# A change to a kernel

A Trainium2 kernel in raw Bass. Each change is traced through the code before it is run; then its result is given, and at the end why.

## The inputs

The reference program's inputs, by name, type and shape:

~~~text
L0_attn_x: float32 [8, 512, 128]
L0_ffn_gate_weight: float32 [64, 128]
L0_ffn_e_bias: float32 [64]
L0_ffn_w1: float32 [64, 64, 128]
L0_ffn_w2: float32 [64, 128, 64]
L0_ffn_w3: float32 [64, 64, 128]
L0_ffn_shared_gate: float32 [128, 128]
L0_ffn_shared_up: float32 [128, 128]
L0_ffn_shared_down: float32 [128, 128]
~~~

## The kernel

This version passes the check below. Parts that the changes do not touch are left out, as marked.

~~~python
from contextlib import ExitStack
import concourse.bass as bass
from concourse import mybir
ALU = mybir.AluOpType
ACT = mybir.ActivationFunctionType
AX = mybir.AxisListType
F32 = mybir.dt.float32
BF16 = mybir.dt.bfloat16
I32 = mybir.dt.int32
U32 = mybir.dt.uint32
P = 128
BATCHES, TOKENS, DIM = 8, 512, 128
HEADS = 16
HD = DIM // HEADS
TILES = TOKENS // P
# ... lines 16 to 20 left out
EXPERTS, TOP, GROUPS, TOP_GROUPS = 64, 8, 8, 4
# ... lines 22 to 24 left out
FF = 64
SCALE = 2.5
NORM_EPS = 1e-5
ALL_TOKENS = BATCHES * TOKENS
REC = DIM + EXPERTS + 1
W_COL, TOK_COL = DIM, DIM + EXPERTS
SUMS = 4
ACC_ROWS = ALL_TOKENS + CAP
# ... lines 33 to 47 stand in the diff
PHASES = {"prologue": PREP_JOBS, "first": PREP_JOBS, "mid": list(SLOT_OF), "last": POST_JOBS, "epilogue": POST_JOBS}
RUNS = {"prologue": 1, "first": 1, "mid": BATCHES - 2, "last": 1, "epilogue": 1}
PREP_STEPS = ["high", "rest", "middle", "low", "square", "norms", "largest",
# ... lines 51 to 62 stand in the diff
    with ExitStack() as ctx:
        def sb(name, shape, dt=F32):
            return ctx.enter_context(nc.sbuf_tensor(name, shape, dt))
        def psum(name, shape, dt=F32):
            return ctx.enter_context(nc.psum_tensor(name, shape, dt))
        def sem(name):
            return ctx.enter_context(nc.semaphore(name))
        records = nc.dram_tensor("records", (SLOTS, REC), F32, kind="Internal").ap()
        sums = [nc.dram_tensor(f"sums{j}", (ACC_ROWS, DIM), F32, kind="Internal").ap() for j in range(SUMS)]
# ... lines 72 to 80 left out
        token = sb("token", [P, TILES])
# ... lines 82 to 88 left out
        w2n = sb("w2n", [P, EXPERTS, FF])
        X = sb("X", [P, BATCHES * TILES * DIM])
        V = sb("V", [P, TILES, HEADS, VCOLS])
        centred = sb("centred", [P, 3, TILES * DIM])
# ... lines 93 to 96 left out
        slow_flag = sb("slow_flag", [P, BATCHES], I32)
        neg_small = sb("neg_small", [P, 1])
        shift = sb("shift", [P, BATCHES])
        AK = sb("AK", [P, TILES, HEADS, HEAD_ROWS], BF16)
        AQ = sb("AQ", [P, TILES, HEADS, HEAD_ROWS], BF16)
        LR = sb("LR", [P, HEADS // 2, 2, TOKENS], BF16)
        E = sb("E", [P, 2, QUAD, 2, TOKENS])
        OT = sb("OT", [P, TOKENS])
        rden = sb("rden", [P, TILES, QUAD])
        O = sb("O", [P, TILES, DIM])
# ... lines 107 to 111 left out
        rstd0 = sb("rstd0", [P, TILES])
# ... lines 113 to 115 left out
        x1 = sb("x1", [P, TILES, DIM])
        x1T = sb("x1T", [P, TOKENS])
        eg = sb("eg", [P, TOKENS])
        sg = sb("sg", [P, TOKENS])
        hT = sb("hT", [P, TOKENS])
        el = sb("el", [P, TILES * EXPERTS])
        scores = sb("scores", [P, TILES * EXPERTS])
        sfc = sb("sfc", [P, TILES * EXPERTS])
        hi4 = sb("hi4", [P, 32, 4])
        lo4 = sb("lo4", [P, 32, 4])
        hi2 = sb("hi2", [P, 32, 2])
        t2 = sb("t2", [P, 32, 2])
        u2 = sb("u2", [P, 32, 2])
        lo2 = sb("lo2", [P, 32, 2])
        hi1 = sb("hi1", [P, 32])
        t1 = sb("t1", [P, 32])
        u1 = sb("u1", [P, 32])
# ... lines 133 to 141 left out
        mask = sb("mask", [P, TILES * EXPERTS])
        mask_b = sb("mask_b", [P, TILES, EXPERTS], BF16)
        wsel = sb("wsel", [P, TILES * EXPERTS])
        wsum = sb("wsum", [P, TILES])
        count = sb("count", [P, EXPERTS])
        pos = sb("pos", [P, TILES * EXPERTS])
# ... lines 148 to 151 left out
        rec = sb("rec", [P, TILES, REC])
# ... lines 153 to 157 left out
        eh = X[:, 4 * GROUP_OF * REC:4 * GROUP_OF * REC + 2 * GROUP_OF * FF].rearrange(
            "p (s i f) -> p s i f", s=2, i=GROUP_OF)
        xeT = free_f32[:, 0:2 * GROUP_OF * CAP].rearrange("p (s c) -> p s c", s=2)
        h = free_f32[:, 8 * CAP:8 * CAP + 8 * FF].rearrange("p (s f) -> p s f", s=2)
        ehT = free_f32[:, 8 * CAP + 8 * FF:12 * CAP + 8 * FF].rearrange("p (s c) -> p s c", s=2)
        ye = centred[:, 0:2, :].rearrange("p s (i d) -> p s i d", i=GROUP_OF)
        weight = sb("weight", [P, 4, GROUP_OF])
        number = sb("number", [P, 4, GROUP_OF])
        target = sb("target", [P, 2, GROUP_OF], U32)
        last_y = [O, x1]
# ... lines 168 to 174 left out
        S = psum("S", [P, 4, 512])
        PV = [psum(f"PV{o}", [P, 512]) for o in range(2)]
        M = [psum(f"M{o}", [P, 512]) for o in range(2)]
        Mb = [m[:, :].bitcast(BF16) for m in M]
# ... lines 179 to 183 left out
        small_ready = sem("small_ready")
# ... lines 185 to 187 left out
        written = [sem(f"written{o}") for o in range(2)]
        read = [sem(f"read{o}") for o in range(2)]
# ... lines 190 to 200 left out
        row_scored = sem("row_scored")
        row_read = sem("row_read")
        row_parts = sem("row_parts")
        post = sem("post")
# ... lines 205 to 210 stand in the diff
        x_turned = sem("x_turned")
        x_copied = sem("x_copied")
# ... lines 213 to 218 stand in the diff
        weighted = sem("weighted")
        taken = sem("taken")
        added = [sem(f"added{j}") for j in range(SUMS)]
        parts_loaded = [sem(f"parts_loaded{j}") for j in range(2)]
# ... lines 223 to 228 left out
        def wait(eng, s, value):
            if isinstance(value, int):
                if value > 0:
                    eng.wait_ge(s, value)
            else:
                eng.wait_ge(s, value)
                eng.sem_inc(carrier, 1)
        def jobs_before(phase, b, bank):
            n = 0
            for name, jobs in PHASES.items():
                here = sum(BANK[j] == bank for j in jobs)
# ... lines 240 to 242 left out
        def job(phase, b, name):
            bank = BANK[name]
            here = [j for j in PHASES[phase] if BANK[j] == bank]
            return bank, jobs_before(phase, b, bank) + here.index(name)
        epilogue_end = [jobs_before("epilogue", 0, o) + sum(BANK[j] == o for j in POST_JOBS) for o in range(2)]
        def prep_at(q, step):
            return q * len(PREP_STEPS) + PREP_STEPS.index(step) + 1
        def post_at(p, step):
            return p * len(POST_STEPS) + POST_STEPS.index(step) + 1
        def act_post_at(p, step):
            return p * len(ACT_POST_STEPS) + ACT_POST_STEPS.index(step) + 1
# ... lines 254 to 257 left out
        def tokens_of(t, q, i=0, n=TILES):
            return t[:, bass.ds(q * TILES * DIM + i * DIM, n * DIM)]
        def iterations(eng, body):
            body("first", 0)
            with eng.Fori(1, BATCHES - 1) as b:
# ... lines 263 to 266 left out
        def _(sp):
# ... lines 268 to 280 left out
            sp.wait_ge(small_ready, 3)
# ... lines 282 to 287 left out
            sp.dma_start(w13[0:FF, :, :], w1.rearrange("e f h -> f e h")).then_inc(weights_loaded, 16)
            sp.dma_start(w13[FF:P, :, :], w3.rearrange("e f h -> f e h")).then_inc(weights_loaded, 16)
            sp.dma_start(w2n[:, :, :], w2.rearrange("e h f -> h e f")).then_inc(weights_loaded, 16)
            sp.wait_ge(scattered, 16 * BATCHES * TILES * TOP)
# ... lines 292 to 305 left out
            for j in range(SUMS):
                sp.wait_ge(added[j], 16 * STEPS)
# ... lines 308 to 320 left out
            with sp.Fori(0, BATCHES // 2 - 1) as r:
# ... lines 322 to 324 left out
            for u in range(2):
                store(BATCHES - 2 + u, u)
            for u in range(2):
                sp.wait_ge(stored[u], 16 * BATCHES // 2)
        @block.gpsimd
        def _(pool):
            def fill(t, value):
                nc.gpsimd.memset(t, value).then_inc(setup, 1)
            fill(mean_w[:, :], 1.0 / TOKENS)
# ... lines 334 to 344 left out
            fill(blank[:, 0:TOK_COL], 0.0)
# ... lines 346 to 356 left out
            nc.gpsimd.memset(AK[:, :, :, ROWS:ROWS + PARTS], 1.0).then_inc(constants, 1)
            def reduce_all(q):
                wait(pool, prep, prep_at(q, "largest"))
# ... lines 360 to 365 stand in the diff
                        pool.indirect_dma_start(
                            records, bass.IndirectOffsetOnAxis(ap=index[:, i * TOP + k:i * TOP + k + 1], axis=0),
                            rec[:, i, :], None, bounds_check=SLOTS - 1, oob_is_err=False).then_inc(scattered, 16)
                wait(pool, scattered, 16 * TILES * TOP * (p + 1))
                pool.sem_inc(record_free, 1)
            def batch(phase, b):
                if phase != "last":
                    reduce_all(b + 1)
                if phase != "first":
# ... lines 375 to 381 stand in the diff
            def add_rows(s, u):
                wait(pool, weighted, s + 1)
                for j in range(SUMS):
                    if not isinstance(s, int) or s >= 1:
                        wait(pool, added[j], 16 * s)
                    pool.indirect_dma_start(
                        sums[j], bass.IndirectOffsetOnAxis(ap=target[:, u, j:j + 1], axis=0),
                        ye[:, u, j, :], None, bounds_check=ACC_ROWS - 1, oob_is_err=True,
                        compute_op=ALU.add).then_inc(added[j], 16)
            for s in range(2):
                add_rows(s, s)
            with pool.Fori(1, STEPS // 2) as r:
# ... lines 394 to 396 left out
        def _(pe):
            def begin(phase, b, name):
                bank, n = job(phase, b, name)
                wait(pe, read[bank], n)
                return bank
            def mean(phase, b, q):
                wait(pe, x_loaded, 16 * (q + 1))
                m = begin(phase, b, "mean")
                for i in range(TILES):
                    mm = pe.matmul(M[m][:, 0:DIM], mean_w[:, :], tokens_of(X, q, i, 1), start=i == 0, stop=i == TILES - 1)
                mm.then_inc(written[m], 1)
            def turn(phase, b, q, j):
# ... lines 409 to 411 left out
                for side, A in enumerate((AK, AQ)):
                    for i in range(TILES):
                        mm = pe.transpose(Mb[m][:, side * TOKENS + i * P:side * TOKENS + (i + 1) * P],
                                          A[:, i, 2 * j:2 * j + 2, :].rearrange("p a c -> p (a c)"), ident_b[:, :])
                mm.then_inc(written[m], 1)
            def xt(phase, b, p):
                wait(pe, post, post_at(p, "x1_3"))
                m = begin(phase, b, "xt")
                for i in range(TILES):
                    mm = pe.transpose(M[m][:, i * P:(i + 1) * P], x1[:, i, :], ident[:, :])
                mm.then_inc(written[m], 1)
            def xt_copied(phase, b):
                bank, n = job(phase, b, "xt")
                wait(pe, read[bank], n + 1)
            def gate(phase, b, p):
                xt_copied(phase, b)
                m = begin(phase, b, "gate")
                pe.matmul(M[m][:, :], small_T[:, 1, :], x1T[:, :], start=True, stop=True).then_inc(written[m], 1)
            def logits(phase, b, p):
# ... lines 431 to 434 left out
                mm.then_inc(written[m], 1)
            def up(phase, b, p):
                m = begin(phase, b, "up")
                pe.matmul(M[m][:, :], small_T[:, 2, :], x1T[:, :], start=True, stop=True).then_inc(written[m], 1)
            def down(phase, b, p):
                bank, n = job(phase, b, "up")
                wait(pe, read[bank], n + 1)
# ... lines 442 to 445 left out
                mm.then_inc(written[m], 1)
            def positions(phase, b, p):
                wait(pe, post, post_at(p, "maskb"))
# ... lines 449 to 454 left out
                mm.then_inc(written[m], 1)
            def totals(phase, b, p):
# ... lines 457 to 459 left out
                mm.then_inc(written[m], 1)
# ... lines 461 to 497 left out
            def row_maxima(b):
# ... lines 499 to 519 left out
                with pe.Else():
                    pe.sem_inc(row_scored, 24)
            def batch(phase, b):
                for o in range(2):
                    wait(pe, read[o], jobs_before(phase, b, o))
                wait(pe, prep, prep_at(b, "shift"))
                row_maxima(b)
                for slot in range(SLOTS_PER_BATCH):
# ... lines 528 to 532 left out
                    if slot == 0 and phase != "first":
                        turn_quad(b - 1, QUADS - 1)
                    if slot in (6, 10, 14):
                        turn_quad(b, (slot - 6) // 4)
                    for name, at in SLOT_OF.items():
                        if at == slot and name in PHASES[phase]:
# ... lines 539 to 542 left out
            mean("prologue", 0, 0)
# ... lines 544 to 551 left out
            pe.wait_ge(small_ready, 5)
            iterations(pe, batch)
            turn_quad(BATCHES - 1, QUADS - 1)
            for name in POST_JOBS:
                run_job("epilogue", BATCHES, name)
            pe.wait_ge(weights_loaded, 16 * 3)
            for n in range(WEIGHT_JOBS):
                bank = n % 2
                pe.wait_ge(read[bank], epilogue_end[bank] + n // 2)
                for i in range(4):
# ... lines 562 to 566 left out
                    mm = pe.transpose(M[bank][:, i * P:(i + 1) * P], src, ident[:, :])
                mm.then_inc(written[bank], 1)
            def turn_x(s, u):
                if not isinstance(s, int) or s >= 2:
                    wait(pe, x_copied, s - 1)
                wait(pe, slots_loaded, 16 * (s + 1))
                for i in range(GROUP_OF):
                    mm = pe.transpose(S[:, u % 2, i * CAP:(i + 1) * CAP], slots_in[:, u % 4, i * REC:i * REC + DIM],
                                      ident[:, :])
# ... lines 576 to 582 stand in the diff
                                   w13_flat[:, bass.ds((GROUP_OF * s + i) * P, P)], start=True, stop=True)
                mm.then_inc(up_done, 1)
# ... lines 585 to 591 stand in the diff
            def down_step(s, u):
                wait(pe, h_copied, s + 1)
                for r in range(2):
                    mm = pe.matmul(M[u % 2][:, 2 * r * DIM:(2 * r + 2) * DIM], ehT[:, u % 2, r * CAP:(r + 1) * CAP],
                                   w2bd_flat[:, bass.ds((2 * s + r) * 2 * DIM, 2 * DIM)], start=True, stop=True)
# ... lines 597 to 599 left out
            for o in range(2):
                pe.wait_ge(read[o], epilogue_end[o] + WEIGHT_JOBS // 2)
            pe.wait_ge(pv_read, QUADS * BATCHES)
            pe.wait_ge(exp_done, CHUNKS * BATCHES)
            def step(s, u):
                whole = not isinstance(s, int)
                if whole or s < STEPS:
                    turn_x(s, u)
                if whole or 0 <= s - 1 < STEPS:
                    up_step(s - 1, u - 1)
                if whole or 0 <= s - 2 < STEPS:
                    turn_h(s - 2, u - 2)
                if whole or 0 <= s - 3 < STEPS:
                    if whole or s - 3 >= 2:
                        wait(pe, weighted, s - 4)
                    down_step(s - 3, u - 3)
            for s in range(8):
                step(s, s)
            with pe.Fori(2, STEPS // 4) as r:
                for u in range(4):
                    step(4 * r + u, u + 4)
            for s in range(STEPS, STEPS + 3):
                step(s, s)
        @block.scalar
        def _(act):
            def norm_start(p):
                wait(act, post, post_at(p, "moments3"))
# ... lines 627 to 632 stand in the diff
                nc.scalar.activation(eg[:, :], M[bank][:, :], ACT.Exp, scale=-1.0).then_inc(act_post, 1)
            def exp_logits(phase, b, p):
                bank, n = job(phase, b, "logits")
                wait(act, written[bank], n + 1)
                nc.scalar.activation(el[:, :], M[bank][:, 0:TILES * EXPERTS], ACT.Exp, scale=-1.0
                                     ).then_inc(read[bank], 1)
            def copy_quad(b, g):
# ... lines 640 to 642 left out
                nc.scalar.copy(OT[:, :], PV[g % 2][:, :]).then_inc(quad_copied, 1)
            def batch(phase, b):
                wait(act, prep, prep_at(b, "shift"))
                for slot in range(SLOTS_PER_BATCH):
                    u = slot // 2
                    for i in range(2 * (slot % 2), 2 * (slot % 2) + 2):
# ... lines 649 to 651 left out
                        wait(act, scored, b * CHUNKS + n + 1)
                        nc.scalar.activation(E[:, u % 2, i, :, :], S[:, 2 * (n % 2):2 * (n % 2) + 2, :], ACT.Exp,
                                             bias=shift[:, bass.ds(b, 1)]).then_inc(exp_done, 1)
                        if slot == 0 and i == 0 and phase != "first":
# ... lines 656 to 661 stand in the diff
                        nc.scalar.copy(V[:, :, :, 0:HD],
                                       tokens_of(X, b).rearrange("p (i h d) -> p i h d", i=TILES, h=HEADS)
                                       ).then_inc(v_built, 1)
# ... lines 665 to 682 stand in the diff
                    nc.scalar.copy(w13[:, 4 * n:4 * n + 4, :], M[1][:, :].rearrange("p (a c) -> p a c", a=4)
                                   ).then_inc(read[1], 1)
                else:
                    r = 4 * (n - EXPERTS // 4)
                    act.wait_ge(w2_cleared, 1)
                    src = M[1][:, :].rearrange("p (a c) -> p a c", a=4)
                    nc.scalar.copy(w2bd[0:FF, r:r + 4, 0:DIM], src[0:FF, :, :])
                    nc.scalar.copy(w2bd[FF:P, r:r + 4, DIM:2 * DIM], src[FF:P, :, :]).then_inc(read[1], 1)
            def copy_x(s, u):
                wait(act, x_turned, s + 1)
                if not isinstance(s, int) or s >= 2:
                    wait(act, up_done, s - 1)
                nc.scalar.copy(xeT[:, u % 2, :], S[:, u % 2, :]).then_inc(x_copied, 1)
# ... lines 696 to 710 stand in the diff
                for u in range(2):
                    step(2 * r + u, u + 2)
            step(STEPS, STEPS)
            def last_norm(q, u):
                wait(act, summed, sum_at(q, "moments3"))
                nc.scalar.activation(last_log[:, u, :], last_moments[:, u, :, 1], ACT.Ln, bias=eps[:, :]).then_inc(act_fin, 1)
                wait(act, act_fin, 2 * q + 1)
                nc.scalar.activation(last_rstd0[:, u, :], last_log[:, u, :], ACT.Exp, scale=-0.5).then_inc(act_fin, 1)
            with act.Fori(0, BATCHES // 2) as r:
# ... lines 720 to 722 left out
        def _(dve):
            v = nc.vector
            def refine(step, after, ready, moments, rstd0, rstd):
                step("veps", v.tensor_scalar(veps[:, :], moments[:, :, 1], NORM_EPS, None, ALU.add))
                ready()
                step("r2", v.tensor_tensor(r2[:, :], rstd0, rstd0, ALU.mult))
# ... lines 729 to 731 left out
                step("corr", v.tensor_scalar(r2[:, :], r2[:, :], -0.5, 1.5, ALU.mult, ALU.add))
                after("corr")
                step("rstd", v.tensor_tensor(rstd, r2[:, :], rstd0, ALU.mult))
# ... lines 735 to 741 left out
            def leave(b, g):
                src = PV[g % 2][:, :].rearrange("p (i h c) -> p i h c", i=TILES, h=QUAD)
                wait(dve, quad_turned, QUADS * b + g + 1)
                wait(dve, pv_read, QUADS * b + g)
                v.reciprocal(rden[:, :, :], src[:, :, :, HD]).then_inc(pv_recip, 1)
                wait(dve, pv_recip, QUADS * b + g + 1)
                dst = O[:, :, g * QUAD * HD:(g + 1) * QUAD * HD].rearrange("p i (h d) -> p i h d", h=QUAD)
                v.tensor_tensor(dst, src[:, :, :, 0:HD], rden[:, :, :].unsqueeze(3).to_broadcast([P, TILES, QUAD, HD]),
                                ALU.mult).then_inc(pv_read, 1)
            def row_maxima(b):
                flag = dve.value_load(slow_flag[0:1, bass.ds(b, 1)], min_val=0, max_val=1)
                with dve.If(flag > 0):
                    for hd in range(HEADS):
                        wait(dve, row_scored, b * 24 + hd + 1)
                        v.tensor_reduce(row_max[:, hd, :], S[:, :, :], AX.X, ALU.max, negate=True).then_inc(row_read, 1)
# ... lines 757 to 768 left out
                    for q in range(HEADS // 2):
                        wait(dve, row_scored, b * 24 + HEADS + q + 1)
                        v.tensor_copy(LR[:, q, 1, :], Sb[:, 0:TOKENS]).then_inc(row_read, 1)
                    v.memset(AQ[:, :, :, ROWS:ROWS + PARTS], 0.0).then_inc(row_parts, 1)
                with dve.Else():
                    dve.sem_inc(row_read, 24)
                    dve.sem_inc(row_parts, 6)
            def operand(A, lo, hi):
                return A[:, :, :, lo:hi].rearrange("p i h c -> p (i h) c")
            def prep_parts(phase, b, q, step, after):
                bank, n = job(phase, b, "mean")
                wait(dve, written[bank], n + 1)
                wait(dve, x_loaded, 16 * (q + 1))
                v.tensor_tensor(xc[:, :].rearrange("p (i d) -> p i d", i=TILES),
                                tokens_of(X, q).rearrange("p (i d) -> p i d", i=TILES),
                                M[bank][:, 0:DIM].unsqueeze(1).to_broadcast([P, TILES, DIM]),
                                ALU.subtract).then_inc(read[bank], 1)
                wait(dve, read[bank], n + 1)
# ... lines 787 to 795 left out
            def prep_rows(step, after):
                step("square", v.tensor_tensor(square[:, :], xc[:, :], xc[:, :], ALU.mult))
                after("square")
                step("norms", v.tensor_reduce(norms[:, :], square[:, :].rearrange("p (g d) -> p g d", d=HD), AX.X, ALU.add))
# ... lines 800 to 818 left out
            def take_turned(phase, b, j):
                bank, n = job(phase, b, f"lr{j}")
                wait(dve, written[bank], n + 1)
                v.tensor_copy(LR[:, j, :, :].rearrange("p a t -> p (a t)"), Mb[bank]).then_inc(read[bank], 1)
# ... lines 823 to 825 left out
                def step(self, name, ins):
                    assert self.names[self.order] == name, (self.names[self.order], name)
                    self.order += 1
                    ins.then_inc(self.s, 1)
                def after(self, name):
                    wait(dve, self.s, self.base + self.names.index(name) + 1)
            def post_norm(p, t):
                t.step("y", v.tensor_tensor(O[:, :, :].rearrange("p i d -> p (i d)"), O[:, :, :].rearrange("p i d -> p (i d)"),
                                            tokens_of(X, p), ALU.add))
                t.after("y")
                moments_of(t.step, t.after, O, stats, moments)
            def post_x1(p, t):
# ... lines 838 to 868 stand in the diff
                                              ALU.add))
                t.after("sfc")
                s8 = sfc[:, :].rearrange("p (g e) -> p g e", e=PER_GROUP)
                t.step("hi4", v.tensor_tensor(hi4[:, :, :], s8[:, :, 0:4], s8[:, :, 4:8], ALU.max))
                t.step("lo4", v.tensor_tensor(lo4[:, :, :], s8[:, :, 0:4], s8[:, :, 4:8], ALU.min))
                t.after("lo4")
                t.step("hi2", v.tensor_tensor(hi2[:, :, :], hi4[:, :, 0:2], hi4[:, :, 2:4], ALU.max))
                t.step("t2", v.tensor_tensor(t2[:, :, :], hi4[:, :, 0:2], hi4[:, :, 2:4], ALU.min))
                t.step("u2", v.tensor_tensor(u2[:, :, :], lo4[:, :, 0:2], lo4[:, :, 2:4], ALU.max))
                t.after("u2")
                t.step("lo2", v.tensor_tensor(lo2[:, :, :], t2[:, :, :], u2[:, :, :], ALU.max))
                t.step("hi1", v.tensor_tensor(hi1[:, :], hi2[:, :, 0], hi2[:, :, 1], ALU.max))
                t.step("t1", v.tensor_tensor(t1[:, :], hi2[:, :, 0], hi2[:, :, 1], ALU.min))
                t.after("lo2")
                t.step("u1", v.tensor_tensor(u1[:, :], lo2[:, :, 0], lo2[:, :, 1], ALU.max))
                t.after("u1")
                t.step("lo1", v.tensor_tensor(lo1[:, :], t1[:, :], u1[:, :], ALU.max))
                t.after("lo1")
                t.step("gs", v.tensor_tensor(gs[:, :, :].rearrange("p i g -> p (i g)"), hi1[:, :], lo1[:, :], ALU.add))
# ... lines 888 to 899 left out
                t.step("rank", v.tensor_reduce(rank[:, :], gt[:, :, :, :].rearrange("p i a c -> p (i a) c"), AX.X, ALU.add))
                t.after("rank")
                t.step("keep", v.tensor_scalar(keep[:, :], rank[:, :], float(TOP_GROUPS), None, ALU.is_lt))
# ... lines 903 to 906 left out
                t.step("tmp0", v.tensor_scalar(tmp[:, :], tmp[:, :], 0.0, None, ALU.add))
# ... lines 908 to 914 left out
                t.step("mask", v.tensor_tensor(mask[:, :], left[:, :], tmp[:, :], ALU.not_equal))
                t.after("mask")
                t.step("maskb", v.tensor_copy(mask_b[:, :, :].rearrange("p i e -> p (i e)"), mask[:, :]))
            def post_shared_out(phase, b, p):
                bank, n = job(phase, b, "down")
                wait(dve, written[bank], n + 1)
                v.tensor_tensor(tokens_of(Z, p), M[bank][:, :], x1[:, :, :].rearrange("p i d -> p (i d)"), ALU.add
                                ).then_inc(read[bank], 1)
            def post_record(p, t):
                ie = lambda a: a[:, :].rearrange("p (i e) -> p i e", i=TILES)
                t.step("wsel", v.tensor_tensor(wsel[:, :], mask[:, :], scores[:, :], ALU.mult))
                t.after("wsel")
                t.step("wsum", v.tensor_reduce(wsum[:, :], ie(wsel), AX.X, ALU.add))
                t.after("wsum")
                t.step("wsum2", v.tensor_scalar(wsum[:, :], wsum[:, :], 1e-20, 1.0 / SCALE, ALU.add, ALU.mult))
                t.after("wsum2")
                t.step("wrec", v.reciprocal(wsum[:, :], wsum[:, :]))
                t.after("wrec")
# ... lines 933 to 942 stand in the diff
                wait(dve, written[bank], n + 1)
                v.tensor_tensor(ie(pos), M[bank][:, 0:TILES * EXPERTS].rearrange("p (i e) -> p i e", i=TILES),
                                count[:, :].unsqueeze(1).to_broadcast([P, TILES, EXPERTS]), ALU.add).then_inc(read[bank], 1)
                wait(dve, read[bank], n + 1)
                t.step("kept", v.scalar_tensor_tensor(kept[:, :], pos[:, :], float(CAP), mask[:, :], ALU.is_lt, ALU.mult))
                t.step("room", v.tensor_tensor(ie(key), slot_base[:, :].unsqueeze(1).to_broadcast([P, TILES, EXPERTS]),
                                               ie(pos), ALU.subtract))
                t.after("room")
                t.step("key", v.tensor_tensor(key[:, :], key[:, :], kept[:, :], ALU.mult))
                t.after("key")
                for i in range(TILES):
                    t.step(f"slots{i}", v.max(best[:, i, :], ie(key)[:, i, :]))
                t.after("slots3")
                t.step("index", v.tensor_scalar(index[:, :], best[:, :, :].rearrange("p i k -> p (i k)"), -1.0,
                                                float(SLOTS), ALU.mult, ALU.add))
            def post_totals(phase, b, p):
                bank, n = job(phase, b, "totals")
                wait(dve, written[bank], n + 1)
                v.tensor_tensor(count[:, :], M[bank][:, 0:EXPERTS], count[:, :], ALU.add).then_inc(read[bank], 1)
            def batch(phase, b):
                p, q = b - 1, b + 1
                t = Steps(post, POST_STEPS, p * len(POST_STEPS))
                w = Steps(prep, PREP_STEPS, q * len(PREP_STEPS))
                with_post, with_prep = phase != "first", phase != "last"
                row_maxima(b)
                if with_post:
                    leave(p, QUADS - 1)
                    wait(dve, pv_read, QUADS * b)
                    post_norm(p, t)
                if with_prep:
# ... lines 973 to 1007 stand in the diff
            v.memset(PV[0][:, :], 0.0).then_inc(banks_clear, 1)
            v.memset(PV[1][:, :], 0.0).then_inc(banks_clear, 1)
            dve.wait_ge(setup, SETUP)
            v.tensor_copy(slot_base[:, :], slot_base_i[:, :]).then_inc(small_ready, 1)
            v.tensor_copy(token[:, :], token_i[:, :]).then_inc(small_ready, 1)
            v.tensor_copy(blank[:, TOK_COL:REC], blank_i[:, :]).then_inc(small_ready, 1)
# ... lines 1014 to 1017 left out
            for j in range(8):
                take_turned("prologue", 0, j)
            prep_shift(0, w.step, w.after)
            dve.wait_ge(small_turned, 1)
            v.tensor_copy(small_T[:, 0, 0:EXPERTS], PV[1][:, 0:EXPERTS]).then_inc(small_ready, 1)
            v.tensor_copy(small_T[:, 1:4, :], PV[1][:, P:4 * P].rearrange("p (a c) -> p a c", a=3)).then_inc(small_ready, 1)
            dve.wait_ge(small_loaded, 16 * 5)
            dve.wait_ge(small_ready, 5)
            iterations(dve, batch)
            p = BATCHES - 1
            t = Steps(post, POST_STEPS, p * len(POST_STEPS))
            leave(p, QUADS - 1)
# ... lines 1030 to 1038 stand in the diff
            post_totals("epilogue", BATCHES, p)
            v.memset(w2bd, 0.0).then_inc(w2_cleared, 1)
            dve.wait_ge(w2_cleared, 1)
            for n in range(0, WEIGHT_JOBS, 2):
                dve.wait_ge(written[0], epilogue_end[0] + n // 2 + 1)
                src = M[0][:, :].rearrange("p (a c) -> p a c", a=4)
                if n < EXPERTS // 4:
                    v.tensor_copy(w13[:, 4 * n:4 * n + 4, :], src).then_inc(read[0], 1)
                else:
# ... lines 1048 to 1065 stand in the diff
                wait(dve, h_turned, s + 1)
                if not isinstance(s, int) or s >= 2:
                    wait(dve, down_done, s - 1)
                v.tensor_copy(ehT[:, u % 2, :], PV[u % 2][:, 0:2 * CAP]).then_inc(h_copied, 1)
            def take_weights(s, u):
# ... lines 1071 to 1073 left out
                v.tensor_copy(weight[:, u % 4, :], slots_flat[:, bass.ds((u % 4) * GROUP_OF * REC + W_COL + GROUP_OF * s,
                                                                        GROUP_OF, step=REC + 1)])
                v.tensor_copy(number[:, u % 4, :], slots_in[:, u % 4, TOK_COL::REC]).then_inc(taken, 1)
            def weigh_step(s, u):
# ... lines 1078 to 1083 left out
                for i in range(GROUP_OF):
                    last = v.tensor_scalar(ye[:, u % 2, i, :], M[u % 2][:, i * DIM:(i + 1) * DIM],
                                           weight[:, u % 4, i:i + 1], None, ALU.mult)
                last.then_inc(weighted, 1)
            def step(s, u):
                whole = not isinstance(s, int)
# ... lines 1090 to 1100 stand in the diff
                for u in range(4):
                    step(4 * r + u, u + 4)
            for s in range(STEPS, STEPS + 3):
                step(s, s)
            def last_sum(q, even, u):
# ... lines 1106 to 1110 left out
                t.step("a01", v.tensor_tensor(a[:, :], sums_in[:, SUMS * u, :], sums_in[:, SUMS * u + 1, :], ALU.add))
                t.step("a23", v.tensor_tensor(c[:, :], sums_in[:, SUMS * u + 2, :], sums_in[:, SUMS * u + 3, :], ALU.add))
                t.after("a23")
                t.step("sum", v.tensor_tensor(a[:, :], a[:, :], c[:, :], ALU.add))
# ... lines 1115 to 1117 left out
                t.step("y", v.tensor_tensor(y[:, :, :].rearrange("p i d -> p (i d)"), a[:, :], tokens_of(Z, q), ALU.add))
                t.after("y")
                moments_of(t.step, t.after, y, last_stats[:, u], last_moments[:, u])
            def last_out(q, even, u):
# ... lines 1122 to 1129 left out
                for i in range(TILES):
                    t.step(f"out{i}", v.tensor_scalar(normed[:, u, i * DIM:(i + 1) * DIM], last_y[u][:, i, :],
# ... lines 1132 to 1138 left out
            with dve.Fori(1, BATCHES // 2 - 1) as r:
# ... lines 1140 to 1143 left out
            last_sum(BATCHES - 1, BATCHES - 2, 1)
# ... lines 1145 to 1161 left out
~~~

## The check

Each version is built for the chip and then run in the instruction-level simulator with its race detector on. The run must end, and the outputs must be finite and agree with the reference within bounds. A version can fail by a data race, a semaphore race, a deadlock, NaN or inf, wrong values, a read of memory that it has not written, or a refusal by the build. The simulator fills memory that was never written with NaN and refuses most reads of bytes that still belong to an earlier tile.

## Change 1, to the kernel above

~~~diff
--- before.py
+++ after.py
@@ -33,15 +33,16 @@
 GROUP_OF = 4
 STEPS = EXPERTS // GROUP_OF
 BELOW_ALL = -1e30
+LARGEST_LOG = 1e19
 QUAD = 4
 QUADS = HEADS // QUAD
 UNITS = 2 * QUADS
 SLOTS_PER_BATCH = 2 * UNITS
 CHUNKS = 2 * HEADS
-BANK = {"mean": 0, "xt": 1, "gate": 0, "logits": 1, "up": 0, "down": 1, "pos": 1, "totals": 1,
-        "lr0": 0, "lr1": 0, "lr2": 0, "lr3": 1, "lr4": 0, "lr5": 1, "lr6": 0, "lr7": 1}
-SLOT_OF = {"mean": 0, "xt": 3, "gate": 4, "logits": 5, "up": 6, "down": 8, "lr0": 8, "pos": 9, "lr1": 9,
-           "totals": 10, "lr2": 10, "lr3": 11, "lr4": 12, "lr5": 13, "lr6": 15, "lr7": 15}
+BANK = {"mean": 0, "xt": 1, "gate": 0, "logits": 1, "up": 1, "lr0": 0, "lr1": 1, "down": 0, "lr2": 1, "lr3": 0,
+        "pos": 1, "lr4": 0, "totals": 1, "lr5": 1, "lr6": 0, "lr7": 1}
+SLOT_OF = {"mean": 0, "xt": 4, "gate": 5, "logits": 5, "up": 6, "lr0": 7, "lr1": 7, "down": 8, "lr2": 8, "lr3": 11,
+           "pos": 11, "lr4": 12, "totals": 12, "lr5": 13, "lr6": 15, "lr7": 15}
 PREP_JOBS = ["mean"] + [f"lr{j}" for j in range(8)]
 POST_JOBS = ["xt", "gate", "logits", "up", "down", "pos", "totals"]
 WEIGHT_JOBS = EXPERTS // 4 + EXPERTS // 8
@@ -51,12 +52,12 @@
               "r24", "r40", "l0", "l24", "l40", "slow", "neg_small", "shift"]
 POST_STEPS = (["y"] + [f"stats{i}" for i in range(4)] + [f"moments{i}" for i in range(4)]
               + ["veps", "r2", "vr2", "corr", "rstd"] + [f"x1_{i}" for i in range(4)]
-              + ["g1", "grec", "s1", "scores", "sfc", "hi4", "lo4", "hi2", "t2", "u2", "lo2", "hi1", "t1", "u1",
+              + ["g1", "s1", "scores", "sfc", "hi4", "lo4", "hi2", "t2", "u2", "lo2", "hi1", "t1", "u1",
                  "lo1", "gs", "ge", "gt", "geL", "beats", "rank", "keep", "tmp", "tmp0"]
               + [f"top{i}" for i in range(4)] + [f"rest{i}" for i in range(4)]
-              + ["mask", "maskb", "wsel", "wsum", "wsum2", "wrec", "recw", "recx", "rectok", "tokens",
+              + ["mask", "maskb", "wsel", "wsum", "wsum2", "wrec", "recw",
                  "kept", "room", "key"] + [f"slots{i}" for i in range(4)] + ["index"])
-ACT_POST_STEPS = ["log", "rstd0", "exp_gate"]
+ACT_POST_STEPS = ["log", "rstd0", "exp_gate", "gate_log", "gate_sigmoid"]
 SUM_STEPS = ["a01", "a23", "sum", "y"] + [f"stats{i}" for i in range(4)] + [f"moments{i}" for i in range(4)]
 OUT_STEPS = ["veps", "r2", "vr2", "corr", "rstd"] + [f"out{i}" for i in range(4)]
 def post_norm_block(nc, x, gate_w, e_bias, w1, w2, w3, s_gate, s_up, s_down, out):
@@ -205,6 +206,7 @@
         act_post = sem("act_post")
         scattered = sem("scattered")
         record_free = sem("record_free")
+        record = sem("record")
         w2_cleared = sem("w2_cleared")
         w2_ready = sem("w2_ready")
         slots_loaded = sem("slots_loaded")
@@ -213,6 +215,7 @@
         up_done = sem("up_done")
         exp_up = sem("exp_up")
         silu = sem("silu")
+        sigmoid = sem("sigmoid")
         h_turned = sem("h_turned")
         h_copied = sem("h_copied")
         down_done = sem("down_done")
@@ -360,6 +363,12 @@
                 nc.gpsimd.partition_all_reduce(largest_all[:, :], largest[:, :], P, bass.bass_isa.ReduceOp.max
                                                ).then_inc(all_reduced, 1)
             def scatter(p):
+                wait(pool, post, post_at(p, "x1_3"))
+                nc.gpsimd.tensor_copy(rec[:, :, 0:DIM], x1[:, :, :]).then_inc(record, 1)
+                nc.gpsimd.tensor_copy(rec[:, :, TOK_COL], token[:, :]).then_inc(record, 1)
+                wait(pool, record, 3 * p + 3)
+                nc.gpsimd.tensor_scalar(token[:, :], token[:, :], float(TOKENS), None, ALU.add).then_inc(record, 1)
+                wait(pool, record, 3 * p + 4)
                 wait(pool, post, post_at(p, "index"))
                 for i in range(TILES):
                     for k in range(TOP):
@@ -375,7 +384,9 @@
                     scatter(b - 1)
             reduce_all(0)
             pool.wait_ge(records_blank, 16)
+            pool.wait_ge(small_ready, 3)
             pool.sem_inc(record_free, 1)
+            pool.sem_inc(record, 1)
             iterations(pool, batch)
             scatter(BATCHES - 1)
             pool.wait_ge(dram_blank, 16 * SUMS)
@@ -576,7 +587,7 @@
                 mm.then_inc(x_turned, 1)
             def up_step(s, u):
                 if not isinstance(s, int) or s >= 2:
-                    wait(pe, silu, 4 * s - 4)
+                    wait(pe, silu, 3 * s - 3)
                 wait(pe, x_copied, s + 1)
                 for i in range(GROUP_OF):
                     mm = pe.matmul(S[:, 2 + u % 2, i * P:(i + 1) * P], xeT[:, u % 2, i * CAP:(i + 1) * CAP],
@@ -585,7 +596,7 @@
             def turn_h(s, u):
                 if not isinstance(s, int) or s >= 2:
                     wait(pe, h_copied, s - 1)
-                wait(pe, silu, 4 * s + 4)
+                wait(pe, silu, 3 * s + 3)
                 for r in range(2):
                     mm = pe.transpose(PV[u % 2][:, r * P:(r + 1) * P], h[:, u % 2, r * P:(r + 1) * P], ident[:, :])
                 mm.then_inc(h_turned, 1)
@@ -627,6 +638,15 @@
                 nc.scalar.activation(log_v[:, :], moments[:, :, 1], ACT.Ln, bias=eps[:, :]).then_inc(act_post, 1)
                 wait(act, act_post, act_post_at(p, "log"))
                 nc.scalar.activation(rstd0[:, :], log_v[:, :], ACT.Exp, scale=-0.5).then_inc(act_post, 1)
+            def copy_x1T(phase, b):
+                bank, n = job(phase, b, "xt")
+                wait(act, written[bank], n + 1)
+                nc.scalar.copy(x1T[:, :], M[bank][:, :]).then_inc(read[bank], 1)
+            def gate_sigmoid(p):
+                wait(act, post, post_at(p, "g1"))
+                nc.scalar.activation(eg[:, :], sg[:, :], ACT.Ln).then_inc(act_post, 1)
+                wait(act, act_post, act_post_at(p, "gate_log"))
+                nc.scalar.activation(eg[:, :], eg[:, :], ACT.Exp, scale=-1.0).then_inc(act_post, 1)
             def exp_gate(phase, b, p):
                 bank, n = job(phase, b, "gate")
                 wait(act, written[bank], n + 1)
@@ -656,6 +676,12 @@
                             copy_quad(b - 1, QUADS - 1)
                         if slot in (6, 10, 14) and i == 0:
                             copy_quad(b, (slot - 6) // 4)
+                        if phase != "first" and i % 2 == 0:
+                            if slot == SLOT_OF["xt"] + 1:
+                                copy_x1T(phase, b)
+                            if slot == SLOT_OF["gate"] + 1:
+                                exp_gate(phase, b, b - 1)
+                                exp_logits(phase, b, b - 1)
                     if slot == 0:
                         wait(act, unit_weighed, b * UNITS)
                         wait(act, x_loaded, 16 * (b + 1))
@@ -665,18 +691,18 @@
                     if phase != "first":
                         if slot == 2:
                             norm_start(b - 1)
-                        if slot == SLOT_OF["gate"]:
-                            exp_gate(phase, b, b - 1)
-                        if slot == SLOT_OF["logits"]:
-                            exp_logits(phase, b, b - 1)
+                        if slot == SLOT_OF["gate"] + 1:
+                            gate_sigmoid(b - 1)
             nc.scalar.preload_act_table_set("natural_log_exp_and_others")
             act.wait_ge(setup, SETUP)
             act.wait_ge(banks_clear, 2)
             iterations(act, batch)
             copy_quad(BATCHES - 1, QUADS - 1)
             norm_start(BATCHES - 1)
+            copy_x1T("epilogue", BATCHES)
             exp_gate("epilogue", BATCHES, BATCHES - 1)
             exp_logits("epilogue", BATCHES, BATCHES - 1)
+            gate_sigmoid(BATCHES - 1)
             for n in range(1, WEIGHT_JOBS, 2):
                 act.wait_ge(written[1], epilogue_end[1] + n // 2 + 1)
                 if n < EXPERTS // 4:
@@ -696,15 +722,23 @@
             def exp_step(s, u):
                 wait(act, up_done, s + 1)
                 if not isinstance(s, int) or s >= 2:
-                    wait(act, silu, 4 * s - 4)
-                nc.scalar.activation(eh[:, u % 2, :, :], S[:, 2 + u % 2, :].rearrange(
-                    "p (i c) -> p i c", i=GROUP_OF)[:, :, 0:FF], ACT.Exp, scale=-1.0).then_inc(exp_up, 1)
+                    wait(act, silu, 3 * s - 3)
+                e = eh[:, u % 2, :, :]
+                nc.scalar.activation(e, S[:, 2 + u % 2, :].rearrange("p (i c) -> p i c", i=GROUP_OF)[:, :, 0:FF],
+                                     ACT.Exp, scale=-1.0).then_inc(exp_up, 1)
+            def sigmoid_step(s, u):
+                e = eh[:, u % 2, :, :]
+                wait(act, silu, 3 * s + 1)
+                nc.scalar.activation(e, e, ACT.Ln).then_inc(sigmoid, 1)
+                wait(act, sigmoid, 2 * s + 1)
+                nc.scalar.activation(e, e, ACT.Exp, scale=-1.0).then_inc(sigmoid, 1)
             def step(s, u):
                 whole = not isinstance(s, int)
                 if whole or s < STEPS:
                     copy_x(s, u)
                 if whole or 0 <= s - 1 < STEPS:
                     exp_step(s - 1, u - 1)
+                    sigmoid_step(s - 1, u - 1)
             step(0, 0)
             step(1, 1)
             with act.Fori(1, STEPS // 2) as r:
@@ -838,31 +872,28 @@
                 t.after("moments3")
                 refine(t.step, t.after, lambda: wait(dve, act_post, act_post_at(p, "rstd0")),
                        moments, rstd0[:, :], rstd[:, :])
+                wait(dve, record, 3 * p + 1)
                 for i in range(TILES):
                     t.step(f"x1_{i}", v.tensor_scalar(x1[:, i, :], O[:, i, :], moments[:, i, 0:1], rstd[:, i:i + 1],
                                                       ALU.subtract, ALU.mult))
-            def post_x1T(phase, b):
-                bank, n = job(phase, b, "xt")
-                wait(dve, written[bank], n + 1)
-                v.tensor_copy(x1T[:, :], M[bank][:, :]).then_inc(read[bank], 1)
             def post_shared(phase, b, p, t):
                 wait(dve, act_post, act_post_at(p, "exp_gate"))
-                t.step("g1", v.tensor_scalar(sg[:, :], eg[:, :], 1.0, None, ALU.add))
-                t.after("g1")
-                t.step("grec", v.reciprocal(eg[:, :], sg[:, :]))
-                t.after("grec")
+                t.step("g1", v.tensor_scalar(sg[:, :], eg[:, :], LARGEST_LOG, 1.0, ALU.min, ALU.add))
+            def post_shared_h(phase, b, p, t):
+                wait(dve, act_post, act_post_at(p, "gate_sigmoid"))
                 bank, n = job(phase, b, "gate")
                 v.tensor_tensor(sg[:, :], M[bank][:, :], eg[:, :], ALU.mult).then_inc(read[bank], 1)
                 wait(dve, read[bank], n + 1)
                 bank, n = job(phase, b, "up")
                 wait(dve, written[bank], n + 1)
                 v.tensor_tensor(hT[:, :], M[bank][:, :], sg[:, :], ALU.mult).then_inc(read[bank], 1)
-            def post_route(phase, b, p, t):
+            def post_scores(phase, b, p, t):
                 bank, n = job(phase, b, "logits")
                 wait(dve, read[bank], n + 1)
                 t.step("s1", v.tensor_scalar(scores[:, :], el[:, :], 1.0, None, ALU.add))
                 t.after("s1")
                 t.step("scores", v.reciprocal(scores[:, :], scores[:, :]))
+            def post_route(p, t):
                 t.after("scores")
                 ie = lambda a: a[:, :].rearrange("p (i e) -> p i e", i=TILES)
                 t.step("sfc", v.tensor_tensor(ie(sfc), ie(scores), bias[:, :].unsqueeze(1).to_broadcast([P, TILES, EXPERTS]),
@@ -933,10 +964,6 @@
                 wait(dve, record_free, p + 1)
                 t.step("recw", v.tensor_tensor(rec[:, :, W_COL:W_COL + EXPERTS], ie(scores),
                                                wsum[:, :].unsqueeze(2).to_broadcast([P, TILES, EXPERTS]), ALU.mult))
-                t.step("recx", v.tensor_copy(rec[:, :, 0:DIM], x1[:, :, :]))
-                t.step("rectok", v.tensor_copy(rec[:, :, TOK_COL], token[:, :]))
-                t.after("rectok")
-                t.step("tokens", v.tensor_scalar(token[:, :], token[:, :], float(TOKENS), None, ALU.add))
             def post_pos(phase, b, p, t):
                 bank, n = job(phase, b, "pos")
                 ie = lambda a: a[:, :].rearrange("p (i e) -> p i e", i=TILES)
@@ -973,35 +1000,37 @@
                     prep_parts(phase, b, q, w.step, w.after)
                 if with_post:
                     post_x1(p, t)
-                    post_x1T(phase, b)
                 if with_prep:
                     prep_rows(w.step, w.after)
                 if with_post:
                     post_shared(phase, b, p, t)
-                    post_route(phase, b, p, t)
-                    post_shared_out(phase, b, p)
+                    post_scores(phase, b, p, t)
+                    post_shared_h(phase, b, p, t)
+                if with_prep:
+                    take_turned(phase, b, 0)
+                    take_turned(phase, b, 1)
                 leave(b, 0)
                 if with_post:
+                    post_route(p, t)
+                    post_shared_out(phase, b, p)
+                if with_prep:
+                    take_turned(phase, b, 2)
+                    take_turned(phase, b, 3)
+                if with_post:
                     post_record(p, t)
+                    post_pos(phase, b, p, t)
+                leave(b, 1)
                 if with_prep:
-                    take_turned(phase, b, 0)
-                if with_post:
-                    post_pos(phase, b, p, t)
-                if with_prep:
-                    take_turned(phase, b, 1)
+                    take_turned(phase, b, 4)
                 if with_post:
                     post_totals(phase, b, p)
                 if with_prep:
-                    take_turned(phase, b, 2)
-                leave(b, 1)
-                if with_prep:
-                    for j in range(3, 6):
-                        take_turned(phase, b, j)
+                    take_turned(phase, b, 5)
                     prep_shift(q, w.step, w.after)
                 leave(b, 2)
                 if with_prep:
-                    for j in range(6, 8):
-                        take_turned(phase, b, j)
+                    take_turned(phase, b, 6)
+                    take_turned(phase, b, 7)
                     assert w.order == len(PREP_STEPS)
                 if with_post:
                     assert t.order == len(POST_STEPS)
@@ -1030,9 +1059,10 @@
             wait(dve, pv_read, QUADS * BATCHES)
             post_norm(p, t)
             post_x1(p, t)
-            post_x1T("epilogue", BATCHES)
             post_shared("epilogue", BATCHES, p, t)
-            post_route("epilogue", BATCHES, p, t)
+            post_scores("epilogue", BATCHES, p, t)
+            post_shared_h("epilogue", BATCHES, p, t)
+            post_route(p, t)
             post_shared_out("epilogue", BATCHES, p)
             post_record(p, t)
             post_pos("epilogue", BATCHES, p, t)
@@ -1048,18 +1078,18 @@
                     r = 4 * (n - EXPERTS // 4)
                     v.tensor_copy(w2bd[0:FF, r:r + 4, 0:DIM], src[0:FF, :, :])
                     v.tensor_copy(w2bd[FF:P, r:r + 4, DIM:2 * DIM], src[FF:P, :, :]).then_inc(read[0], 1)
+            def add_one(s, u):
+                e = eh[:, u % 2, :, :]
+                wait(dve, exp_up, s + 1)
+                v.tensor_scalar(e, e, LARGEST_LOG, 1.0, ALU.min, ALU.add).then_inc(silu, 1)
             def silu_step(s, u):
                 up_ = S[:, 2 + u % 2, :].rearrange("p (i c) -> p i c", i=GROUP_OF)
                 e = eh[:, u % 2, :, :]
-                wait(dve, exp_up, s + 1)
+                wait(dve, sigmoid, 2 * s + 2)
                 if not isinstance(s, int) or s >= 2:
                     wait(dve, h_turned, s - 1)
-                v.tensor_scalar(e, e, 1.0, None, ALU.add).then_inc(silu, 1)
-                wait(dve, silu, 4 * s + 1)
-                v.reciprocal(e, e).then_inc(silu, 1)
-                wait(dve, silu, 4 * s + 2)
                 v.tensor_tensor(e, up_[:, :, 0:FF], e, ALU.mult).then_inc(silu, 1)
-                wait(dve, silu, 4 * s + 3)
+                wait(dve, silu, 3 * s + 2)
                 v.tensor_tensor(h[:, u % 2, :].rearrange("p (i f) -> p i f", i=GROUP_OF), up_[:, :, FF:2 * FF], e,
                                 ALU.mult).then_inc(silu, 1)
             def copy_h(s, u):
@@ -1090,11 +1120,13 @@
                 if whole or s < STEPS:
                     take_weights(s, u)
                 if whole or 0 <= s - 1 < STEPS:
-                    silu_step(s - 1, u - 1)
+                    add_one(s - 1, u - 1)
                 if whole or 0 <= s - 2 < STEPS:
                     copy_h(s - 2, u - 2)
                 if whole or 0 <= s - 3 < STEPS:
                     weigh_step(s - 3, u - 3)
+                if whole or 0 <= s - 1 < STEPS:
+                    silu_step(s - 1, u - 1)
             for s in range(8):
                 step(s, s)
             with dve.Fori(2, STEPS // 4) as r:
~~~

### Trace

1. Hunks in order.
 - `LARGEST_LOG`; `BANK` and `SLOT_OF` reordered: `up` to bank 1, `down` to bank 0, lr jobs moved.
 - `POST_STEPS` loses grec, recx, rectok, tokens; `ACT_POST_STEPS` gains gate_log, gate_sigmoid.
 - New semaphores `record`, `sigmoid`.
 - GPSIMD `scatter` fills `rec` from `x1` and `token`, and advances `token`; start-up gains a `small_ready` wait and a `record` increment.
 - PE waits on `silu` go from 4 to 3 per step.
 - ScalarE gains `copy_x1T`, `gate_sigmoid`, `sigmoid_step`, with new slots.
 - VectorE waits on `record`, loses `post_x1T`, both reciprocals of the gates and three record steps; batch order and expert steps change.

2. Job order per bank, middle trip. Bank 0 by `SLOT_OF`: mean, gate, lr0, down, lr3, lr4, lr6 (7). Bank 1: xt, logits, up, lr1, lr2, pos, totals, lr5, lr7 (9). The dict's slots run 0,4,5,5,6,7,7,8,8,11,11,12,12,13,15,15, so issue order equals list order, which `job` indexes. VectorE makes the `read` increments of mean, gate, up, lr0, lr1, down, lr2, lr3, pos, lr4, totals, lr5, lr6, lr7; ScalarE those of xt and logits. Both bank sequences match. Each write waits `read[bank]` >= n and each read increments after `written` n+1, so a count has one possible producer. In "last" and the epilogue, bank 0 is gate, down and bank 1 is xt, logits, up, pos, totals, which also matches. In the prologue lr0..lr7 are taken in order.

3. Does `LR` get overwritten while PE still scores with it? By the shapes of `E` (QUAD heads, two key tiles per unit), quad g would occupy slots 4g to 4g+3 and use `LR` 2g and 2g+1. New turns: lr0, lr1 at 7; lr2 at 8, lr3 at 11; lr4 at 12, lr5 at 13; lr6, lr7 at 15. Each comes after its quad's slots, the last pair after the scoring in slot 15. The scoring lines are left out, but `turn_quad` at slot 6 waits for ScalarE's copy, which follows the exp of chunk 12, so that scoring stands ahead of the jobs. `take_turned` waits on `written`, and the Trainium skill states that matmuls complete in program order.

4. Can the engines lock in slots 4 to 8? PE does xt in slot 4 after `x1_3`. In slot 5 `gate` waits for xt's read; ScalarE copies after chunk 10, scored at the head of PE slot 5. In slot 6 ScalarE runs chunk 12, `copy_quad`, `exp_gate`, `exp_logits`; PE's `up` waits only for the logits read. ScalarE then takes chunk 13 and waits g1; VectorE gives g1 after `exp_gate`, then scores after the logits read. `gate_sigmoid` finishes, VectorE reads gate and up, and PE's lr0 (slot 7) and down (slot 8) go on. `leave(b, 0)` waits a turn from slot 6 and comes before quad 2 needs `PV[0]`. `leave(b, 1)` follows `post_pos`, which needs PE slot 11; the slot 10 turn precedes that. No cycle.

5. Gate buffers. `g1` writes `sg`; Ln reads `sg` into `eg` after `post` g1, so VectorE's read of `eg` is complete. Exp in place waits gate_log. VectorE overwrites `sg` only after gate_sigmoid. The bank 0 read by ScalarE is finished before VectorE reads the same bank through that wait, so no PSUM collision. `act_post` counts five per batch in list order. With e capped at 1e19, Ln gets at most about 1e19, and exp(-ln) is near 1e-19: finite. The loaded set `natural_log_exp_and_others` has both functions per the Trainium skill.

6. `x1T` and `el`. ScalarE overwrites `x1T` after `written` for the new xt, which PE issues after the earlier gate, logits and up. `el` is written after the new logits, long after VectorE's earlier s1 and up read. Closed.

7. `record` counts. Start: 1. Batch 0: two copies give 3, `3 * p + 3` = 3; the add gives 4, `3 * p + 4` = 4. Batch 1: 6, then 7. Batch 7: 24, then 25. VectorE's `3 * p + 1` before x1(p) is 1, 4, ..., 22, meaning the previous token add, hence the copy from `x1`, has finished.

8. Who else touches `rec` and `token`? `recw` writes columns 128 to 191; GPSIMD writes 0 to 127 and 192. The old scatter DMAs are awaited by `wait(pool, scattered, ...)` before the next copy. `index` follows recw on VectorE's counter, so the DMAs see all columns. `token` is first written by VectorE, covered by `pool.wait_ge(small_ready, 3)`; its in-place add waits both copies, and `3 * p + 4` orders the next read. All operands are SBUF, legal for GPSIMD.

9. Can GPSIMD stall VectorE? In batch b it does `reduce_all(b+1)`, then `scatter(b-1)`. x1(b-1) needs the token add of b-2, issued in batch b-1 after x1_3(b-2) and largest(b), both earlier VectorE work. Closed; the last batch and final `scatter(7)` behave alike. The later reuse of `x1` through `last_y` follows the sums DMAs, behind the copy.

10. `POST_STEPS` against calls: x1_3, g1, s1, scores, sfc ... wrec, recw, kept, room, key, slots, index. The assert on names holds; removed `after` waits belonged to removed steps, and `sfc` still waits "scores".

11. Expert steps. `silu` for s: add 3s+1, products 3s+2 and 3s+3. ScalarE waits 3s+1, then `sigmoid` 2s+1; VectorE waits 2s+2. s=0: 1, 1, 2, then 2 and 3. s=8: 25, 17, 18. s=15: 46, 31, 32, ending at 48, which PE's `turn_h` wants. `up_step` and `exp_step` wait 3s-3, all products through s-2, guarding both `S` and `eh` halves. Every s from 0 to 15 occurs in ScalarE's and VectorE's loops.

12. Is there a cycle in VectorE's new order? In step s, `copy_h(s-2)` needs PE's `turn_h(s-2)`, which needs silu(s-2) of VectorE step s-1. `weigh_step(s-3)` needs down(s-3), which needs copy_h(s-3), also step s-1. `silu_step(s-1)` comes last and needs ScalarE, which needs only `add_one(s-1)` placed before it. No cycle.

13. Weighing. Nothing open was found. The riskiest new access is the cross-engine copy out of `x1`, closed by `wait(dve, record, 3 * p + 1)`; next is `LR` reuse under the earlier slots, closed by the PE order, with some scoring lines unseen. The forecast is a pass.

Verdict before the run: it passes the check (chance of passing: 86 in 100).

### Result

The version passed the check.

## Why change 1 passed

A near version failed with a data race:

~~~text
RaceCondition: Single-core race (core 0)
WRITE(x1) without proper synchronization with prior op READ(x1) which is Pool instruction #32, but this WRITE is only synchronized with Pool instructions through #31.
Prior Instruction I-323 :  PL TensorCopy out=[dt.float32@rec_set:[[772, 128], [193, 4], [1, 128]]] in=[dt.float32@x1_set:[[512, 128], [1, 512]]]  update:S[record]++1
[cut]
~~~

From that version to this one:

~~~diff
--- before.py
+++ after.py
@@ -367,7 +367,7 @@
                 nc.gpsimd.tensor_copy(rec[:, :, 0:DIM], x1[:, :, :]).then_inc(record, 1)
                 nc.gpsimd.tensor_copy(rec[:, :, TOK_COL], token[:, :]).then_inc(record, 1)
-                wait(pool, record, 3 * p + 2)
+                wait(pool, record, 3 * p + 3)
                 nc.gpsimd.tensor_scalar(token[:, :], token[:, :], float(TOKENS), None, ALU.add).then_inc(record, 1)
-                wait(pool, record, 3 * p + 3)
+                wait(pool, record, 3 * p + 4)
                 wait(pool, post, post_at(p, "index"))
                 for i in range(TILES):
@@ -387,4 +387,5 @@
             pool.wait_ge(small_ready, 3)
             pool.sem_inc(record_free, 1)
+            pool.sem_inc(record, 1)
             iterations(pool, batch)
             scatter(BATCHES - 1)
@@ -872,4 +873,5 @@
                 refine(t.step, t.after, lambda: wait(dve, act_post, act_post_at(p, "rstd0")),
                        moments, rstd0[:, :], rstd[:, :])
+                wait(dve, record, 3 * p + 1)
                 for i in range(TILES):
                     t.step(f"x1_{i}", v.tensor_scalar(x1[:, i, :], O[:, i, :], moments[:, i, 0:1], rstd[:, i:i + 1],
~~~

The easiest place to break is `x1`. The change moves its copy into `rec` from VectorE (`recx`, ordered there by `t.after("rectok")`, which comes after it on the same engine) to GPSIMD. VectorE then overwrites `x1` for the next batch.

The deciding rule, from the message, is that a write must be ordered after the other engine's earlier read. `wait(dve, record, 3 * p + 1)` does this. `record` starts at 1 and each scatter adds 3, so VectorE waits for 1, 4, ..., 22. Each value from 4 on is reached only by the previous `token` add. That add waits for `3 * p + 3`, both copies, so the read of `x1` is done.

The near version had no `record` wait on VectorE. Its GPSIMD counts were consistent from zero (2, then 3), and the extra `pool.sem_inc(record, 1)` only shifts them by one. Its message names the Pool TensorCopy out of `x1` as #32, with the write ordered only through #31. The writer is not named; it is likely an `x1_{i}` step of the next batch. `wait(dve, record_free, p + 1)` did not help, since it stands at `recw`, after those steps.

On a chip. No chip run of this version is shown, and a pass in the simulator leaves that open.

The trace in hindsight. The forecast was right. Steps 7 and 13 decided it: the counts 1, 4, ..., 22 and the `record` wait before `x1`, which is the very line the near version lacked.

Step 12 is false in "ScalarE, which needs only `add_one(s-1)`": in that step ScalarE also waits for `x_turned` in `copy_x`, `up_done` in `copy_x` and `exp_step`, and `silu` of earlier steps. Those lead to PE work fed by earlier VectorE steps, so no cycle follows.

Steps 3 and 4 rest partly on left-out scoring, `turn_quad` and `copy_quad` lines; the pass settles, for the simulator, the doubts about `LR` reuse and slot order there.

To carry over. When a copy out of a reused buffer moves to another engine, check that the buffer's next writer waits on a semaphore that the copy's completion must precede. A wait placed after that write, like `record_free` here, does not order it.
